# A change to a kernel

A Trainium2 kernel in Tile for eight cores. Each change is traced through the code before it is run; then its result is given, and at the end why.

## The inputs

From the reference program:

~~~python
kernel_name = 'mk_conv_attn_hybrid_d2_conv_nchw512_r4_6087c5'
~~~

The reference program's inputs, by name, type and shape, before any split over the cores:

~~~text
x: bfloat16 [32, 128, 32, 32]
L0_conv_gn_w: bfloat16 [128]
L0_conv_gn_b: bfloat16 [128]
L0_conv_qkv_w: bfloat16 [384, 128]
L0_conv_qkv_b: bfloat16 [384]
L0_conv_proj_w: bfloat16 [128, 128]
L0_conv_proj_b: bfloat16 [128]
L1_attn_in_proj_w: bfloat16 [384, 128]
L1_attn_in_proj_b: bfloat16 [384]
L1_attn_out_w: bfloat16 [128, 128]
L1_attn_out_b: bfloat16 [128]
L1_attn_ln1_g: bfloat16 [128]
L1_attn_ln1_b: bfloat16 [128]
L1_attn_w1: bfloat16 [512, 128]
L1_attn_b1: bfloat16 [512]
L1_attn_w2: bfloat16 [128, 512]
L1_attn_b2: bfloat16 [128]
L1_attn_ln2_g: bfloat16 [128]
L1_attn_ln2_b: bfloat16 [128]
L1_ffn_kernel: bfloat16 [128, 128]
L1_ffn_bias: bfloat16 [128]
L1_ffn_input_scale: bfloat16 [1]
L1_ffn_kernel_scale: bfloat16 [1]
L1_ffn_output_grad_scale: bfloat16 [1]
~~~

## The kernel

This version passes the check below.

~~~python
import numpy as np
import ml_dtypes
from concourse import mybir
import concourse.bass as bass
from concourse.kernels.custom_comms.mesh import tile_mesh_allgather_device
from concourse.libnrt import ArmIdentity, get_dma_mask_from_physical
F32 = mybir.dt.float32
BF = mybir.dt.bfloat16
U16 = mybir.dt.uint16
I32 = mybir.dt.int32
A = mybir.AluOpType
AF = mybir.ActivationFunctionType
ET = mybir.EngineType
AX = mybir.AxisListType
NB = 4
CH = 512
def input_shard_spec():
    return {"x": (("core_a", "core_b", "hbm"), None, None, None)}
GAP = 2
LIVE = 8
PACE = 3
HEAD = 18
LAM = 1.0
HOLD = 1200
ALT = 100
HALVED = set()
PIECES3 = [(NB - 1, 0, 512), (NB - 1, 512, 1024)]
WARM = (8, 2, 1, 2)
RC_MAX = 1e25
RC_MIN = 1e-25
def _const_arrays():
    bf = ml_dtypes.bfloat16
    ident = np.eye(128, dtype=np.float32)
    cen = ident - 1.0 / 128
    sel = np.zeros((128, 2, 32), np.float32)
    for s in range(2):
        sel[:, s, 16 * s:16 * s + 16] = 1.0 / 128
    sc = np.zeros((128, 8), np.float32)
    for g in range(8):
        sc[16 * g, g] = 1.0
    cb = np.concatenate([ident, cen, sel.reshape(128, 64), sc], axis=1).astype(bf)
    grp = np.kron(np.eye(32), np.full((4, 4), 0.25)).astype(np.float32)
    c = np.arange(128)
    me = (((c >> 4) & 1) == 0).astype(np.float32)
    cf = np.concatenate([grp, me[:, None], 1 - me[:, None]], axis=1).astype(np.float32)
    return cb, cf
class Model:
    def __init__(self):
        self.e = {"pe": 0.0, "act": 0.0, "dve": 0.0, "pool": 0.0}
        self.t = 0.0
        self.out = 0.0
        self.slots = {"G": [0.0] * 8}
        self.used = []
        self.pool = True
    def begin(self, t):
        self.t = self.out = t
        self.used = []
    def slot(self, kind):
        q = self.slots[kind]
        f = q.pop(0)
        f = f if f < 1e11 else self.e["pe"] + 900
        q.append(1e12)
        self.e["pe"] = max(self.e["pe"], f)
        self.used.append((kind, q, len(q) - 1))
    def pe(self, cost):
        self.e["pe"] = max(self.e["pe"], self.t) + cost
    def op(self, eng, cost, after="pe"):
        t0 = max(self.t, self.e["pe"] + 170) if after == "pe" else self.out
        self.e[eng] = max(self.e[eng], t0) + cost
        self.out = max(self.out, self.e[eng] + 60)
    def fin(self, eng, cost):
        return max(self.e[eng], max(self.t, self.e["pe"] + 170)) + cost
    def end(self):
        self.out = max(self.out, self.e["pe"])
        for k, q in self.slots.items():
            for i, v in enumerate(q):
                if v == 1e12:
                    q[i] = self.out
        return self.out
def kernel(tc, ins, outs):
    nc = tc.nc
    out = outs[0]
    PS = bass.MemoryType.PSUM
    arms = {ArmIdentity(k, n=128).logical: ArmIdentity(k, n=128) for k in range(128)}
    cb_np, cf_np = _const_arrays()
    cb_d = nc.inline_tensor(cb_np, name="cst_bf")
    cf_d = nc.inline_tensor(cf_np, name="cst_f")
    M = Model()
    from contextlib import ExitStack
    with ExitStack() as es:
        P = lambda name, bufs, **k: es.enter_context(tc.tile_pool(name=name, bufs=bufs, **k))
        wp = P("wp", 1)
        bigp = P("big", 3)
        sl = P("sl", 1)
        class Sel:
            def __init__(self, pool):
                self.pool = pool
            def tile(self, shape, dt, tag, name, **k):
                if not safe[0]:
                    return self.pool.tile(shape, dt, tag=tag, name=name, **k)
                tag = {"zsq1": "zsq", "zsq2": "zsq", "zsq3": "zsq", "zsq4": "zsq", "z2": "z", "z3": "z", "z4": "z",
                       "aT": "zsq", "y": "q", "qE512": "zsq", "Pn": "hh", "sd": "hh", "y2": "On", "t2": "u", "yq": "k", "qw512": "xh"}.get(tag, tag)
                return sl.tile(shape, dt, tag="s" + tag, name="s" + name)
        safe = [False]
        big = Sel(bigp)
        wk = Sel(P("wk", 2))
        sm = Sel(P("sm", 4))
        psG = P("psG", 8, space=PS)
        V, S, T, GP = nc.vector, nc.scalar, nc.tensor, nc.gpsimd
        def G(shape=(128, 512), dt=F32):
            M.slot("G")
            return psG.tile(list(shape), dt, tag="G", name="g")
        def mm(o, l, r, start=True, stop=True):
            n = 1
            for d in r.shape[1:]:
                n *= d
            M.pe(max(25, n * 0.515))
            T.matmul(o, l, r, start=start, stop=stop)
        def tr(o, i):
            M.pe(66)
            T.transpose(o, i, ident)
        def evac(o, p, bias=None, relu=False):
            n = 1
            for d in o.shape[1:]:
                n *= d
            ca, cd = 50 + .83 * n + (94 if bias is not None else 0), 64 + 1.04 * n + (60 if bias is not None else 0)
            if M.fin("act", ca) <= M.fin("dve", cd):
                M.op("act", ca)
                if bias is None:
                    S.copy(o, p)
                else:
                    S.activation(o, p, AF.Relu if relu else AF.Identity, bias=bias)
            else:
                M.op("dve", cd)
                if bias is None:
                    V.tensor_copy(o, p)
                elif relu:
                    V.tensor_scalar(o, p, bias, 0.0, A.add, A.max)
                else:
                    V.tensor_scalar(o, p, bias, None, A.add)
        def tt(o, a, b, op):
            w = o.shape[-1] / 512
            fp = max(M.e["pool"], M.out) + 50 + 1060 * w
            fd = max(M.e["dve"], M.out) + (1 + LAM) * (60 + 300 * w)
            if fp < fd and M.pool and not safe[0]:
                M.op("pool", 50 + 1060 * w, "out")
                GP.tensor_tensor(o, a, b, op)
            else:
                M.op("dve", 60 + 300 * w, "out")
                V.tensor_tensor(o, a, b, op)
        def evac_sq(z, zsq, p, bias):
            w = z.shape[-1] / 512
            cd, ca, cs, cp = 120 + 540 * w, 144 + 427 * w, 60 + 300 * w, 50 + 1060 * w
            d0, a0 = M.fin("dve", cd), M.fin("act", ca)
            z0 = min(a0, d0) + 60
            zc = ca if a0 <= d0 else cd
            both = max(a0, d0) + LAM * (ca + cd)
            sdve = max(M.e["dve"] if a0 <= d0 else d0, z0) + cs + LAM * (zc + cs)
            spool = max(M.e["pool"], z0) + cp + LAM * zc if M.pool else 1e15
            if safe[0] or both < min(sdve, spool):
                M.op("dve", cd)
                V.tensor_scalar(z, p, bias, None, A.add)
                M.op("act", ca)
                S.activation(zsq, p, AF.Square, bias=bias)
            else:
                evac(z, p, bias)
                if spool < sdve:
                    M.op("pool", cp, "out")
                    GP.tensor_tensor(zsq, z, z, A.mult)
                else:
                    M.op("dve", cs, "out")
                    V.tensor_tensor(zsq, z, z, A.mult)
        S.preload_act_table_set("natural_log_exp_and_others")
        xs = [wp.tile([128, 1024], BF, name=f"xs{b}") for b in range(NB)]
        cb = wp.tile([128, 328], BF, name="cb")
        cf = wp.tile([128, 130], F32, name="cf")
        wqkv = wp.tile([128, 3, 128], BF, name="wqkv")
        rowsg = wp.tile([32, 128], BF, name="rowsg")
        V.memset(rowsg[:], 0.0)
        rows0 = wp.tile([32, 128], BF, name="rows0")
        rows1 = wp.tile([32, 128], BF, name="rows1")
        V.memset(rows0[:], 0.0)
        V.memset(rows1[:], 0.0)
        wpr = wp.tile([128, 128], BF, name="wpr")
        xv = [ins["x"][b].rearrange("c h w -> c (h w)") for b in range(NB)]
        dm = wp.tile([128, 512], BF, name="dm")
        V.memset(dm[:], 0.0)
        nc.sync.dma_start(out=xs[0][:, 0:512], in_=xv[0][:, 0:512])
        nc.scalar.dma_start(out=xs[0][:, 512:1024], in_=xv[0][:, 512:1024])
        nc.sync.dma_start(out=wqkv[:], in_=ins["L0_conv_qkv_w"].rearrange("(t o) c -> o t c", t=3))
        nc.sync.dma_start(out=cf[:], in_=cf_d[:])
        nc.scalar.dma_start(out=cb[:], in_=cb_d[:])
        nc.gpsimd.dma_start(out=rowsg[0:1, :], in_=ins["L0_conv_gn_w"].rearrange("(t c) -> t c", t=1))
        nc.gpsimd.dma_start(out=rowsg[1:2, :], in_=ins["L0_conv_gn_b"].rearrange("(t c) -> t c", t=1))
        nc.sync.dma_start(out=wpr[:], in_=ins["L0_conv_proj_w"][:, :])
        ri = {"L0_conv_gn_w": 0, "L0_conv_gn_b": 1}
        def load_rows(tile, src, engs):
            r0 = 0
            for i, (nm, n) in enumerate(src):
                ri[nm] = r0
                engs[i % len(engs)].dma_start(out=tile[r0:r0 + n, :], in_=ins[nm].rearrange("(t c) -> t c", t=n))
                r0 += n
        load_rows(rows0, [("L0_conv_qkv_b", 3), ("L0_conv_proj_b", 1)], [nc.gpsimd])
        nc.sync.dma_start(out=xs[1][:], in_=xv[1])
        win = wp.tile([128, 3, 128], BF, name="win")
        wo = wp.tile([128, 128], BF, name="wo")
        w1 = wp.tile([128, 4, 128], BF, name="w1")
        w2 = wp.tile([128, 512], BF, name="w2")
        wf = wp.tile([128, 128], BF, name="wf")
        scb = wp.tile([128, 2], BF, name="scb")
        nc.sync.dma_start(out=win[:], in_=ins["L1_attn_in_proj_w"].rearrange("(t o) c -> o t c", t=3))
        load_rows(rows1, [("L1_attn_in_proj_b", 3), ("L1_attn_out_b", 1), ("L1_attn_ln1_g", 1), ("L1_attn_ln1_b", 1),
                          ("L1_attn_b1", 4), ("L1_attn_b2", 1), ("L1_attn_ln2_g", 1), ("L1_attn_ln2_b", 1), ("L1_ffn_bias", 1)],
                  [nc.gpsimd, nc.sync])
        nc.sync.dma_start(out=wo[:], in_=ins["L1_attn_out_w"][:, :])
        nc.sync.dma_start(out=w1[:], in_=ins["L1_attn_w1"].rearrange("(t o) c -> o t c", t=4))
        nc.sync.dma_start(out=w2[:], in_=ins["L1_attn_w2"][:, :])
        nc.sync.dma_start(out=wf[:], in_=ins["L1_ffn_kernel"][:, :])
        nc.gpsimd.dma_start(out=scb[:, 0:1], in_=ins["L1_ffn_input_scale"].rearrange("(a b) -> a b", a=1).to_broadcast([128, 1]))
        nc.gpsimd.dma_start(out=scb[:, 1:2], in_=ins["L1_ffn_kernel_scale"].rearrange("(a b) -> a b", a=1).to_broadcast([128, 1]))
        for b in range(2, NB):
            nc.sync.dma_start(out=xs[b][:], in_=xv[b])
        ident = cb[:, 0:128]
        cen = cb[:, 128:256]
        grp = cf[:, 0:128]
        me, mo = cf[:, 128:129], cf[:, 129:130]
        def sel(s):
            return cb[:, 256 + 32 * s:288 + 32 * s]
        ones = wp.tile([128, 1], BF, name="ones")
        V.memset(ones[:], 1.0)
        epsc = wp.tile([128, 1], F32, name="epsc")
        V.memset(epsc[:], 1e-5)
        sel8 = wp.tile([128, 8, 128], BF, name="sel8")
        rcall = wp.tile([128, 2 * NB, 36], F32, name="rcall")
        cols = {}
        def columns(rows, key):
            pc = G((128, 32), BF)
            tc.keep_in_program_order(T.transpose(pc[:], rows[:], cb[0:32, 0:32]))
            colb = wp.tile([128, 32], BF, name="colb" + key)
            colf = wp.tile([128, 32], F32, name="colf" + key)
            tc.keep_in_program_order(V.tensor_copy(colf[:], pc[:]))
            if key != "g":
                V.tensor_copy(colb[:], pc[:])
            cols[key] = (colb, colf)
        def ck(nm):
            return "g" if "_gn_" in nm else "0" if nm.startswith("L0") else "1"
        def cB(nm, k=0, n=1):
            return cols[ck(nm)][0][:, ri[nm] + k:ri[nm] + k + n]
        def cF(nm, k=0, n=1):
            return cols[ck(nm)][1][:, ri[nm] + k:ri[nm] + k + n]
        scale0 = 128.0 ** -0.5
        W = {}
        gnst = [None] * NB
        def gnstats(b):
            st = sm.tile([128, 12], F32, tag="st", name="st")
            V.bn_stats(st[:, 0:6], xs[b][:, 0:512])
            V.bn_stats(st[:, 6:12], xs[b][:, 512:1024])
            mv = sm.tile([128, 2], F32, tag="mv", name="mv")
            V.bn_aggr(mv[:], st[:])
            V.scalar_tensor_tensor(mv[:, 1:2], mv[:, 0:1], mv[:, 0:1], mv[:, 1:2], A.mult, A.add)
            M.op("dve", 1450, "out")
            gnst[b] = mv
        gnc = [None] * NB
        gpr = [None] * NB
        vts = [None] * NB
        pts = {}
        def gn(b):
            mv = gnst[b]
            pm = G((128, 2))
            mm(pm[:], grp, mv[:])
            gm = sm.tile([128, 2], F32, tag="gm", name="gm")
            V.tensor_copy(gm[:], pm[:])
            ng = sm.tile([128, 1], F32, tag="ng", name="ng")
            V.scalar_tensor_tensor(ng[:], gm[:, 0:1], gm[:, 0:1], gm[:, 1:2], A.mult, A.subtract)
            M.op("dve", 200)
            rl = sm.tile([128, 1], F32, tag="rl", name="rl")
            S.activation(rl[:], ng[:], AF.Ln, bias=epsc[:], scale=-1.0)
            S.activation(rl[:], rl[:], AF.Exp, scale=-0.5)
            M.op("act", 340, "out")
            gw = cF("L0_conv_gn_w")
            mw = sm.tile([128, 1], F32, tag="mw", name="mw")
            V.tensor_scalar(mw[:], gm[:, 0:1], gw, -1.0, A.mult, A.mult)
            bbb = sm.tile([128, 1], BF, tag="bbb", name="bbb")
            V.tensor_scalar(bbb[:], mw[:], rl[:], cF("L0_conv_gn_b"), A.mult, A.add)
            L = sm.tile([128, 128], BF, tag="L", name="L")
            V.tensor_scalar(L[:], W["g0f"][:], rl[:], gw, A.mult, A.mult)
            asc = sm.tile([128, 1], F32, tag="asc", name="asc")
            V.tensor_scalar(asc[:], rl[:], W["gws"][:], None, A.mult)
            M.op("dve", 800, "out")
            yield
            g = big.tile([128, 1024], BF, tag="gp", name="gp")
            ps = [G(), G()]
            pb = G((128, 2))
            mm(pb[:, 0:1], W["g0b"][:], bbb[:])
            mm(ps[0][:], L[:], xs[b][:, 0:512])
            mm(pb[:, 1:2], W["r0b"][:], bbb[:])
            mm(ps[1][:], L[:], xs[b][:, 512:1024])
            be = sm.tile([128, 1], F32, tag="be", name="be")
            V.tensor_scalar(be[:], pb[:, 0:1], W["bqk"][:], asc[:], A.add, A.mult)
            M.op("dve", 150)
            V.tensor_scalar(g[:, 0:512], ps[0][:], asc[:], be[:], A.mult, A.add)
            M.op("dve", 660)
            S.activation(g[:, 512:1024], ps[1][:], AF.Identity, bias=be[:], scale=asc[:])
            M.op("act", 660)
            c1 = sm.tile([128, 1], F32, tag="c1", name="c1")
            V.tensor_scalar(c1[:], pb[:, 1:2], W["c0"][:], None, A.add)
            M.op("dve", 130)
            gnc[b] = c1
            gpr[b] = g
            yield
            yield from gn_v(b, rl)
        def gn_v(b, rl):
            R = sm.tile([128, 128], BF, tag="R", name="R")
            V.tensor_scalar(R[:], W["r0f"][:], rl[:], cF("L0_conv_gn_w"), A.mult, A.mult)
            vt = big.tile([128, 8, 129], BF, tag="vt", name="vt")
            (V if safe[0] else GP).memset(vt[:, :, 128:129], 1.0)
            for h in range(2):
                p = G()
                for j in range(4):
                    m = h * 4 + j
                    mm(p[:, j * 128:(j + 1) * 128], xs[b][:, m * 128:(m + 1) * 128], R[:])
                evac(vt[:, h * 4:(h + 1) * 4, 0:128], p[:].rearrange("p (j c) -> p j c", j=4))
                if h == 0:
                    yield
            vts[b] = vt
        def start0():
            pin = tc.keep_in_program_order
            xb = xs[0]
            pd = G()
            def warm(k, n=512):
                for _ in range(k):
                    pin(T.matmul(pd[:, 0:n], dm[:, 0:128], dm[:, 0:n], start=True, stop=True))
            def pm(o, l, r):
                pin(T.matmul(o, l, r, start=True, stop=True))
            warm(WARM[0])
            st = sm.tile([128, 12], F32, tag="st", name="st")
            pin(V.bn_stats(st[:, 0:6], xb[:, 0:512]))
            pin(V.bn_stats(st[:, 6:12], xb[:, 512:1024]))
            mv = sm.tile([128, 2], F32, tag="mv", name="mv")
            pin(V.bn_aggr(mv[:], st[:]))
            pin(V.scalar_tensor_tensor(mv[:, 1:2], mv[:, 0:1], mv[:, 0:1], mv[:, 1:2], A.mult, A.add))
            pq = G((128, 128))
            pm(pq[:], wqkv[:, 0, :], wqkv[:, 1, :])
            g0f = wp.tile([128, 128], F32, name="g0f")
            g0b = wp.tile([128, 128], BF, name="g0b")
            pin(S.copy(g0f[:], pq[:]))
            pin(S.copy(g0b[:], pq[:]))
            warm(WARM[1], 256)
            pgr = G((128, 2))
            pm(pgr[:], grp, mv[:])
            columns(rowsg, "g")
            pt = G((128, 128), BF)
            pin(T.transpose(pt[:], wpr[:], ident))
            wprT = wp.tile([128, 128], BF, name="wprT")
            pin(S.copy(wprT[:], pt[:]))
            gm = sm.tile([128, 2], F32, tag="gm", name="gm")
            pin(V.tensor_copy(gm[:], pgr[:]))
            ng = sm.tile([128, 1], F32, tag="ng", name="ng")
            pin(V.scalar_tensor_tensor(ng[:], gm[:, 0:1], gm[:, 0:1], gm[:, 1:2], A.mult, A.subtract))
            rl = sm.tile([128, 1], F32, tag="rl", name="rl")
            pin(S.activation(rl[:], ng[:], AF.Ln, bias=epsc[:], scale=-1.0))
            pin(S.activation(rl[:], rl[:], AF.Exp, scale=-0.5))
            gw = cF("L0_conv_gn_w")
            mw = sm.tile([128, 1], F32, tag="mw", name="mw")
            pin(V.tensor_scalar(mw[:], gm[:, 0:1], gw, -1.0, A.mult, A.mult))
            gws = wp.tile([128, 1], F32, name="gws")
            pin(V.tensor_scalar(gws[:], gw, scale0, None, A.mult))
            columns(rows0, "0")
            pr = G((128, 128))
            pm(pr[:], wqkv[:, 2, :], wprT[:])
            pk = G((128, 2))
            pm(pk[:, 0:1], wqkv[:, 1, :], cB("L0_conv_qkv_b", 0))
            pm(pk[:, 1:2], wprT[:], cB("L0_conv_qkv_b", 2))
            bbb = sm.tile([128, 1], BF, tag="bbb", name="bbb")
            pin(S.activation(bbb[:], mw[:], AF.Identity, bias=cF("L0_conv_gn_b"), scale=rl[:]))
            L = sm.tile([128, 128], BF, tag="L", name="L")
            pin(V.tensor_scalar(L[:], g0f[:], rl[:], gw, A.mult, A.mult))
            asc = sm.tile([128, 1], F32, tag="asc", name="asc")
            pin(V.tensor_scalar(asc[:], rl[:], gws[:], None, A.mult))
            bqk = wp.tile([128, 1], F32, name="bqk")
            pin(V.tensor_copy(bqk[:], pk[:, 0:1]))
            warm(WARM[2], 256)
            pb = G((128, 2))
            ps = [G(), G()]
            pm(pb[:, 0:1], g0b[:], bbb[:])
            pm(ps[0][:], L[:], xb[:, 0:512])
            pm(ps[1][:], L[:], xb[:, 512:1024])
            be = sm.tile([128, 1], F32, tag="be", name="be")
            pin(V.tensor_scalar(be[:], pb[:, 0:1], bqk[:], asc[:], A.add, A.mult))
            g = big.tile([128, 1024], BF, tag="gp", name="gp")
            pin(V.tensor_scalar(g[:, 0:256], ps[0][:, 0:256], asc[:], be[:], A.mult, A.add))
            pin(S.activation(g[:, 256:512], ps[0][:, 256:512], AF.Identity, bias=be[:], scale=asc[:]))
            pin(V.tensor_scalar(g[:, 512:1024], ps[1][:], asc[:], be[:], A.mult, A.add))
            r0f = wp.tile([128, 128], F32, name="r0f")
            r0b = wp.tile([128, 128], BF, name="r0b")
            pin(S.copy(r0f[:], pr[:]))
            pin(S.copy(r0b[:], pr[:]))
            warm(WARM[3], 256)
            gpr[0] = g
            W.update(g0f=g0f, g0b=g0b, gws=gws, wprT=wprT, r0f=r0f, r0b=r0b, bqk=bqk)
            M.e.update(pe=6200.0, act=6500.0, dve=6900.0)
            return pb, pk, bbb, rl
        def start0_v(pb, pk, bbb, rl):
            mm(pb[:, 1:2], W["r0b"][:], bbb[:])
            c0 = wp.tile([128, 1], F32, name="c0")
            V.tensor_scalar(c0[:], pk[:, 1:2], cF("L0_conv_proj_b"), None, A.add)
            c1 = sm.tile([128, 1], F32, tag="c1", name="c1")
            V.tensor_scalar(c1[:], pb[:, 1:2], c0[:], None, A.add)
            M.op("dve", 260)
            W["c0"] = c0
            gnc[0] = c1
            yield from gn_v(0, rl)
        def score0(b, c):
            PT = big.tile([128, 8, 512], BF, tag="PT", name="PT", bufs=3)
            pts[b, c] = PT
            if safe[0]:
                for n in range(4):
                    n0 = c * 512 + n * 128
                    ph = [G(), G()]
                    mx = sm.tile([128, 2], F32, tag="mx0", name="mx0")
                    for h in range(2):
                        mm(ph[h][:], gpr[b][:, n0:n0 + 128], xs[b][:, h * 512:(h + 1) * 512])
                        V.tensor_reduce(mx[:, h:h + 1], ph[h][:], op=A.max, axis=AX.X)
                    V.tensor_scalar(mx[:, 0:1], mx[:, 0:1], mx[:, 1:2], -1.0, A.max, A.mult)
                    Pn = wk.tile([128, 1024], BF, tag="Pn", name="Pn")
                    for h in range(2):
                        S.activation(Pn[:, h * 512:(h + 1) * 512], ph[h][:], AF.Exp, bias=mx[:, 0:1])
                    p = G((128, 8, 128), BF)
                    for m in range(8):
                        tr(p[:, m, :], Pn[:, m * 128:(m + 1) * 128])
                    V.tensor_copy(PT[:, :, n * 128:(n + 1) * 128], p[:])
                return
            for m in range(0, 8, 2):
                for h in range(2):
                    p = G()
                    mm(p[:], xs[b][:, (m + h) * 128:(m + h + 1) * 128], gpr[b][:, c * 512:(c + 1) * 512])
                    S.activation(PT[:, m + h, :], p[:], AF.Exp)
                    M.op("act", 478)
                yield
        def prep():
            GP.tensor_copy(sel8[:], cb[:, 320:328].unsqueeze(2).to_broadcast([128, 8, 128]))
            M.op("pool", 1000, "out")
            columns(rows1, "1")
            pw = G((128, 384), BF)
            for t in range(3):
                tr(pw[:, t * 128:(t + 1) * 128], win[:, t, :])
            winT = wp.tile([128, 384], BF, name="winT")
            evac(winT[:], pw[:])
            yield
            pw = G((128, 384))
            mm(pw[:], cen, winT[:])
            wq = wp.tile([128, 128], BF, name="wq")
            V.tensor_scalar(wq[:], pw[:, 0:128], 0.25, None, A.mult)
            wkv = wp.tile([128, 256], BF, name="wkv")
            evac(wkv[:], pw[:, 128:384])
            bq = wp.tile([128, 1], F32, name="bq")
            V.tensor_scalar(bq[:], cF("L1_attn_in_proj_b", 0), 0.25, None, A.mult)
            M.op("dve", 300, "out")
            yield
            pw = G((128, 512), BF)
            for t in range(4):
                tr(pw[:, t * 128:(t + 1) * 128], w1[:, t, :])
            w1T = wp.tile([128, 512], BF, name="w1T")
            evac(w1T[:], pw[:])
            pw = G((128, 128))
            mm(pw[:], wo[:], cen)
            cwo = wp.tile([128, 128], BF, name="cwo")
            evac(cwo[:], pw[:])
            yield
            w1g = wp.tile([128, 512], BF, name="w1g")
            V.tensor_scalar(w1g[:], w1T[:], cF("L1_attn_ln1_g"), None, A.mult)
            pw = G((128, 4))
            for t in range(4):
                mm(pw[:, t:t + 1], w1T[:, t * 128:(t + 1) * 128], cB("L1_attn_ln1_b"))
            b1e = wp.tile([128, 4], F32, name="b1e")
            V.tensor_tensor(b1e[:], pw[:], cF("L1_attn_b1", 0, 4), A.add)
            tmp = sm.tile([128, 1], BF, tag="tmpb", name="tmpb")
            V.tensor_scalar(tmp[:], cF("L1_attn_b2"), cF("L1_attn_ln1_b"), None, A.add)
            pw = G((128, 4))
            mm(pw[:, 0:1], cen, cB("L1_attn_out_b"), True, False)
            mm(pw[:, 0:1], cwo[:], cB("L1_attn_in_proj_b", 2), False, True)
            mm(pw[:, 1:2], cen, tmp[:])
            mm(pw[:, 2:3], cen, cB("L1_attn_ln2_b"))
            cz = wp.tile([128, 3], F32, name="cz")
            V.tensor_copy(cz[:], pw[:, 0:3])
            M.op("dve", 600)
            yield
            pw = G()
            for t in range(4):
                mm(pw[:, t * 128:(t + 1) * 128], w2[:, t * 128:(t + 1) * 128], cen)
            cw2 = wp.tile([128, 512], BF, name="cw2")
            evac(cw2[:], pw[:])
            cg1 = wp.tile([128, 128], BF, name="cg1")
            V.tensor_scalar(cg1[:], cen, cF("L1_attn_ln1_g"), None, A.mult)
            bfin = wp.tile([128, 1], F32, name="bfin")
            V.tensor_scalar(bfin[:], cF("L1_ffn_bias"), cF("L1_attn_ln2_b"), None, A.add)
            M.op("dve", 300)
            yield
            sc = wp.tile([128, 2], F32, name="sc")
            V.tensor_copy(sc[:], scb[:])
            s2 = wp.tile([128, 2], F32, name="s2")
            V.tensor_tensor(s2[:, 0:1], sc[:, 0:1], sc[:, 0:1], A.mult)
            V.tensor_scalar(s2[:, 1:2], s2[:, 0:1], 1e-5, None, A.mult)
            sin = wp.tile([128, 1], F32, name="sin")
            V.scalar_tensor_tensor(sin[:], sc[:, 0:1], -1.0, sc[:, 0:1], A.mult, A.max)
            isk = wp.tile([128, 1], F32, name="isk")
            V.reciprocal(isk[:], sc[:, 1:2])
            ky = wp.tile([128, 128], BF, name="ky")
            V.tensor_scalar(ky[:], wf[:], isk[:], None, A.mult)
            kq = wp.tile([128, 128], BF, name="kq")
            quant(kq[:], ky[:], [128, 128])
            kqs = wp.tile([128, 128], BF, name="kqs")
            V.tensor_scalar(kqs[:], kq[:], sin[:], sc[:, 1:2], A.mult, A.mult)
            M.op("dve", 1000, "out")
            W.update(wq=wq, wk=wkv[:, 0:128], wv=wkv[:, 128:256], bq=bq, cwo=cwo, cz=cz, w1g=w1g, b1e=b1e,
                     cw2=cw2, cg1=cg1, g2=cF("L1_attn_ln2_g"), bfin=bfin, s2=s2, kq=kqs)
        def quant(o, y, shape):
            E = wk.tile(shape, BF, tag="qE" + str(shape[1]), name="qE")
            V.tensor_scalar(E[:].bitcast(U16), y.bitcast(U16), 0x7F80, None, A.bitwise_and)
            V.tensor_scalar(E[:], E[:], 2.0 ** -6, 24.0, A.max, A.mult)
            M.op("dve", 410, "out")
            w_ = wk.tile(shape, BF, tag="qw" + str(shape[1]), name="qw")
            tt(w_[:], y, E[:], A.add)
            tt(w_[:], w_[:], E[:], A.subtract)
            V.tensor_scalar(o, w_[:], 448.0, -448.0, A.min, A.max)
            M.op("dve", 205, "out")
        def ln_apply(o, z, zsq, eps=None, scl=1.0, g=None):
            n = z.shape[-1]
            pv = G((128, 64))
            for s in range(2):
                for j in range(4):
                    c = (j * 128 + s * 64) if n == 512 else j * 64
                    M.pe(10)
                    T.matmul(pv[32 * j:32 * j + 32, :], sel(s), zsq[:, c:c + 64], start=s == 0, stop=s == 1)
            rs = sm.tile([128, 64], F32, tag="rs", name="rs")
            S.activation(rs[:], pv[:], AF.Ln, bias=epsc[:] if eps is None else eps, scale=scl)
            M.op("act", 200)
            rb = sm.tile([128, 64], BF, tag="rb", name="rb")
            S.activation(rb[:], rs[:], AF.Exp, scale=-0.5)
            M.op("act", 105, "out")
            yield
            pbc = G((128, n))
            for q in range(n // 64):
                mm(pbc[:, q * 64:(q + 1) * 64], sel8[:, q * 512 // n, :], rb[:])
            w = n / 512
            fa = M.fin("dve", 70 + 535 * w)
            fc = M.fin("act", 50 + 428 * w) + 60
            fb = min(max(M.e["dve"], fc) + 60 + 300 * w, max(M.e["pool"], fc) + 50 + 1060 * w)
            if fb + ALT < fa and not safe[0]:
                rbc = wk.tile([128, n], BF, tag="rbc", name="rbc")
                if g is None:
                    S.copy(rbc[:], pbc[:])
                else:
                    S.activation(rbc[:], pbc[:], AF.Copy, scale=g)
                M.op("act", 50 + 428 * w + (0 if g is None else 94))
                tt(o, z, rbc[:], A.mult)
            elif g is None:
                V.tensor_tensor(o, pbc[:], z, A.mult)
                M.op("dve", 70 + 535 * w)
            else:
                V.scalar_tensor_tensor(o, pbc[:], g, z, A.mult, A.mult)
                M.op("dve", 70 + 535 * w)
            yield
        def av0(b, c, On, rc0):
            for h in range(2):
                p = G((128, 2, 129))
                for jj in range(2):
                    n = h * 2 + jj
                    for m in range(8):
                        mm(p[:, jj, :], pts[b, c][:, m, n * 128:(n + 1) * 128], vts[b][:, m, :], m == 0, m == 7)
                rc = rc0[:, h * 2:h * 2 + 2].unsqueeze(2)
                V.reciprocal(rc, p[:, :, 128:129])
                V.tensor_tensor(On[:, h * 2:h * 2 + 2, :], p[:, :, 0:128], rc.to_broadcast([128, 2, 128]), A.mult)
                M.op("dve", 420)
                yield
        osb = [wp.tile([128, 1024], BF, name=f"osb{b}") for b in range(NB)]
        v1s = [wp.tile([128, 4, 8, 17], BF, name=f"v1_{i}") for i in range(4)]
        for v1 in v1s:
            GP.memset(v1[:, :, :, 16:17], 1.0)
        def stageC(b, c):
            tk = slice(c * CH, (c + 1) * CH)
            rc0 = rcall[:, b * 2 + c, :]
            yield from score0(b, c)
            On = wk.tile([128, 4, 128], BF, tag="On", name="On")
            yield from av0(b, c, On, rc0)
            t = wk.tile([128, CH], BF, tag="t", name="t", bufs=LIVE)
            p = G()
            on_pe = M.e["dve"] - M.e["act"] > 500
            if on_pe:
                mm(p[:], ident, xs[b][:, tk], True, False)
            for j in range(4):
                mm(p[:, j * 128:(j + 1) * 128], On[:, j, :], ident, j == 0 and not on_pe, j == 3)
            if on_pe:
                S.activation(t[:], p[:], AF.Identity, bias=gnc[b][:])
                M.op("act", 571)
            else:
                V.scalar_tensor_tensor(t[:], p[:], gnc[b][:], xs[b][:, tk], A.add, A.add)
                M.op("dve", 660)
            yield
            p = G()
            mm(p[:], cen, t[:])
            zsq = wk.tile([128, CH], BF, tag="zsq1", name="zsq")
            S.activation(zsq[:], p[:], AF.Square)
            M.op("act", 478)
            u = wk.tile([128, CH], BF, tag="u", name="u", bufs=4)
            yield
            yield from ln_apply(u[:], t[:], zsq)
            q = wk.tile([128, CH], BF, tag="q", name="q")
            p = G()
            mm(p[:], W["wq"][:], u[:])
            evac(q[:], p[:], W["bq"][:])
            k = wk.tile([128, CH], BF, tag="k", name="k")
            p = G()
            mm(p[:], W["wk"], u[:])
            evac(k[:], p[:])
            q2 = wk.tile([128, 2, CH], BF, tag="q2", name="q2")
            V.tensor_scalar(q2[:, 0, :], q[:], me, None, A.mult)
            V.tensor_scalar(q2[:, 1, :], q[:], mo, None, A.mult)
            M.op("dve", 460, "out")
            yield
            if safe[0]:
                v1 = wk.tile([128, 4, 8, 17], BF, tag="v1", name="v1")
                V.memset(v1[:, :, :, 16:17], 1.0)
            else:
                v1 = v1s[(b * 2 + c) % 4]
            p = G()
            for j in range(4):
                mm(p[:, j * 128:(j + 1) * 128], u[:, j * 128:(j + 1) * 128], W["wv"])
            evac(v1[:, :, :, 0:16], p[:].rearrange("p (b h d) -> p b h d", b=4, h=8))
            yield
            pe = wk.tile([128, 4, 256], BF, tag="pe", name="pe")
            if safe[0]:
                for r in range(4):
                    p = G((128, 256))
                    for bl in range(4):
                        for w in range(4):
                            t0 = bl * 128 + w * 32
                            for j in range(2):
                                c0_ = bl * 64 + j * 32
                                T.matmul(p[32 * w:32 * w + 32, c0_:c0_ + 32], q2[32 * r:32 * r + 32, j, t0:t0 + 32],
                                         k[32 * r:32 * r + 32, t0:t0 + 32], start=True, stop=True)
                    sv = p[:].rearrange("p (g k) -> p g k", g=8)
                    mx = sm.tile([128, 8, 1], F32, tag="mx1", name="mx1")
                    V.tensor_reduce(mx[:, :, 0], sv, op=A.max, axis=AX.X)
                    d = wk.tile([128, 8, 32], F32, tag="sd", name="sd")
                    V.tensor_tensor(d[:], sv, mx[:].to_broadcast([128, 8, 32]), A.subtract)
                    eb = wk.tile([128, 256], BF, tag="eb", name="eb")
                    S.activation(eb[:], d[:].rearrange("p g k -> p (g k)"), AF.Exp)
                    V.transpose(pe[:, r, :], eb[:])
            for rp in range(0 if safe[0] else 2):
                ph = [G((128, 256)), G((128, 256))]
                for bl in range(4):
                    for w in range(4):
                        for rr in range(2):
                            r = rp * 2 + rr
                            t0 = bl * 128 + w * 32
                            M.pe(8)
                            T.matmul(ph[rr][32 * w:32 * w + 32, bl * 64:bl * 64 + 64].rearrange("p (j q) -> p j q", j=2),
                                     k[32 * r:32 * r + 32, t0:t0 + 32], q2[32 * r:32 * r + 32, :, t0:t0 + 32],
                                     start=True, stop=True)
                for rr in range(2):
                    S.activation(pe[:, rp * 2 + rr, :], ph[rr][:], AF.Exp)
                    M.op("act", 265)
                yield
            at = wk.tile([128, 4, 128], BF, tag="at", name="at")
            for wpi in range(2):
                ph = [G((128, 8, 17)), G((128, 8, 17))]
                for h in range(8):
                    for bl in range(4):
                        for ww in range(2):
                            w = wpi * 2 + ww
                            q0 = bl * 64 + (h % 2) * 32
                            M.pe(5)
                            T.matmul(ph[ww][32 * bl:32 * bl + 32, h, :], pe[32 * w:32 * w + 32, h // 2, q0:q0 + 32],
                                     v1[32 * w:32 * w + 32, bl, h, :], start=True, stop=True)
                for ww in range(2):
                    w = wpi * 2 + ww
                    rc = rc0[:, 4 + 8 * w:12 + 8 * w].unsqueeze(2)
                    V.reciprocal(rc, ph[ww][:, :, 16:17])
                    V.tensor_tensor(at[:, w, :].rearrange("p (h d) -> p h d", h=8), ph[ww][:, :, 0:16],
                                    rc.to_broadcast([128, 8, 16]), A.mult)
                    M.op("dve", 310)
                yield
            p = G((128, 4, 128), BF)
            for w in range(4):
                tr(p[:, w, :], at[:, w, :])
            aT = wk.tile([128, CH], BF, tag="aT", name="aT")
            ao, ai = aT[:].rearrange("p (b w q) -> p w b q", b=4, w=4), p[:].rearrange("p w (b q) -> p w b q", b=4)
            if M.fin("act", 478) + ALT < M.fin("dve", 335):
                S.copy(ao, ai)
                M.op("act", 478)
            else:
                V.tensor_copy(ao, ai)
                M.op("dve", 335)
            yield
            if (b, c) in HALVED and not safe[0]:
                mid[b, c] = (u, aT, t)
            else:
                yield from tail(b, c, u, aT, t, 0, CH)
        mid = {}
        def tail(b, c, u, aT, t, lo, n):
            tk = slice(c * CH + lo, c * CH + lo + n)
            us, ts = u[:, lo:lo + n], t[:, lo:lo + n]
            h = "" if n == CH else "h"
            def tl(tag, bufs=2):
                return wk.tile([128, n], BF, tag=tag + h, name=tag, **({"bufs": bufs} if n == CH else {}))
            p = G((128, n))
            mm(p[:], cen, us, True, False)
            mm(p[:], W["cwo"][:], aT[:, lo:lo + n], False, True)
            z, zsq = tl("z2"), tl("zsq2")
            evac_sq(z[:], zsq[:], p[:], W["cz"][:, 0:1])
            xh = tl("xh", 3)
            yield
            yield from ln_apply(xh[:], z[:], zsq)
            hh = wk.tile([128, 4, n], BF, tag="hh" + h, name="hh")
            for f in range(4):
                p = G((128, n))
                mm(p[:], W["w1g"][:, f * 128:(f + 1) * 128], xh[:])
                evac(hh[:, f, :], p[:], W["b1e"][:, f:f + 1], True)
                if f % 2:
                    yield
            p = G((128, n))
            mm(p[:], W["cg1"][:], xh[:], True, False)
            for f in range(4):
                mm(p[:], W["cw2"][:, f * 128:(f + 1) * 128], hh[:, f, :], False, f == 3)
            z, zsq = tl("z3"), tl("zsq3")
            evac_sq(z[:], zsq[:], p[:], W["cz"][:, 1:2])
            y2 = tl("y2")
            yield
            yield from ln_apply(y2[:], z[:], zsq, g=W["g2"])
            t2 = tl("t2", 3)
            M.begin(M.t)
            tt(t2[:], y2[:], ts, A.add)
            yield
            p = G((128, n))
            mm(p[:], cen, t2[:])
            z, zsq = tl("z4"), tl("zsq4")
            evac_sq(z[:], zsq[:], p[:], W["cz"][:, 2:3])
            y = tl("y")
            yield
            yield from ln_apply(y[:], z[:], zsq, eps=W["s2"][:, 1:2], scl=W["s2"][:, 0:1])
            yq = tl("yq")
            M.begin(M.t)
            quant(yq[:], y[:], [128, n])
            yield
            p = G((128, n))
            mm(p[:], W["kq"][:], yq[:])
            V.scalar_tensor_tensor(osb[b][:, tk], p[:], W["bfin"][:], t2[:], A.add, A.add)
            M.op("dve", 120 + 540 * n / 512)
        recv = [nc.dram_tensor(f"recv{b}", [7, 128, 1024], BF) for b in range(NB)]
        sall = [nc.dram_tensor(f"sall{b}", [8, 128, 1024], BF) for b in range(NB)]
        recv_s = wp.tile([128, 7, 512], BF, name="recv_s")
        def rv(b, q, lo, hi):
            q = slice(0, 7) if q is None else q - 1
            return recv_s[:, q, lo - 512:hi - 512] if b == NB - 1 and lo >= 512 else recv[b][q, :, lo:hi]
        fmine = wp.tile([128, 16], BF, name="fmine")
        fall = wp.tile([128, 8, 16], BF, name="fall")
        fi = wp.tile([1, 1], I32, name="fi")
        pieces = [(b, 0, 1024) for b in range(NB - 2)] + [(NB - 2, 0, 512), (NB - 2, 512, 1024)] + PIECES3
        with tc.collective(replica_groups=[list(range(8))], shared_outs=[r[:] for r in recv] + [recv_s[:], fall[:]], sems=len(pieces) + 1) as cc:
            def send(i):
                b, lo, hi = pieces[i]
                for arm in tc.SwitchCoreId([ET.Pool, ET.SP], n=128):
                    r = arm.logical % 8
                    if r:
                        dst = arms[arm.logical - r]
                        cc.remote_dma(rv(b, r, lo, hi), osb[b][:, lo:hi], remote_sem=cc.sems[i], pid=dst.pa.pnc,
                                      routing_id=arm.pa.rid, dma_engine_mask=get_dma_mask_from_physical(arm.pa.phys, dst.pa.phys))
                    else:
                        if i == 0:
                            cc.wait_entry_barrier(synchronizes=[])
                        n = sum(bin(get_dma_mask_from_physical(arms[arm.logical + q].pa.phys, arm.pa.phys)).count("1") for q in range(1, 8))
                        ov = lambda q: out[4 * q + b].rearrange("c h w -> c (h w)")[:, lo:hi]
                        nc.sync.dma_start(out=ov(0), in_=osb[b][:, lo:hi])
                        cc.wait_inc(cc.sems[i], n, acquire=[rv(b, None, lo, hi)])
                        src = rv(b, None, lo, hi)
                        if src.tensor.name != recv_s[:].tensor.name:
                            src = src.rearrange("q c f -> c q f")
                        nc.sync.dma_start(out=out.rearrange("(q b) c h w -> b c q (h w)", b=NB)[b, :, 1:8, lo:hi], in_=src)
            flags = {}
            def flag():
                f = wp.tile([128, 2], F32, name="fl")
                V.tensor_reduce(f[:, 0:1], rcall[:], op=A.max, axis=AX.XY)
                V.tensor_reduce(f[:, 1:2], rcall[:], op=A.min, axis=AX.XY)
                V.tensor_scalar(f[:, 0:1], f[:, 0:1], RC_MAX, None, A.is_gt)
                V.tensor_scalar(f[:, 1:2], f[:, 1:2], RC_MIN, None, A.is_lt)
                V.tensor_tensor(fmine[:], f[:, 0:1].to_broadcast([128, 16]), f[:, 1:2].to_broadcast([128, 16]), A.max)
                M.op("dve", 1200, "out")
                cc.remote_dma_broadcast_einops(fall[:], fmine[:], remote_sem=cc.sems[len(pieces)], repeat="R p f -> S p R f")
            def flag_in():
                cc.wait_inc(cc.sems[len(pieces)], 16, acquire=[fall[:]])
                p = G((1, 128))
                mm(p[:], ones[:], fall[:].rearrange("p r f -> p (r f)"))
                fm = wp.tile([1, 1], F32, name="fm")
                V.tensor_reduce(fm[:], p[:], op=A.max, axis=AX.X)
                V.tensor_copy(fi[:], fm[:])
                M.op("dve", 300)
            class Job:
                def __init__(self, kind, b, c, gen, kind0="G"):
                    self.kind, self.b, self.c, self.gen = kind, b, c, gen
                    self.ready, self.idx, self.need = 0.0, 0, kind0
            sent = 0
            fin = set()
            queue = []
            def flush(now):
                while queue and queue[0][1] + HOLD < now:
                    send(queue.pop(0)[0])
            def step(j):
                nonlocal sent
                M.begin(j.ready)
                try:
                    j.need = next(j.gen) or "G"
                    j.idx += 1
                    j.ready = M.end()
                    return True
                except StopIteration:
                    M.end()
                    j.idx = 10 ** 6
                    if j.kind == "C" and (j.b, j.c) in mid:
                        for lo in (0, 256):
                            x = Job("T", j.b, j.c, tail(j.b, j.c, *mid[j.b, j.c], lo, 256))
                            x.ready, x.idx, x.lo = M.out, HEAD, lo
                            cj.append(x)
                        cj.remove(j)
                        j.kind = "H"
                    if j.kind in "CT":
                        for x in range(4 if j.kind == "C" else 2):
                            fin.add((j.b, j.c * 4 + x + (j.lo // 128 if j.kind == "T" else 0)))
                        while sent < len(pieces):
                            b, lo, hi = pieces[sent]
                            if all((b, x) in fin for x in range(lo // 128, hi // 128)):
                                queue.append((sent, M.out))
                                sent += 1
                            else:
                                break
                    return False
            M.begin(0.0)
            s0v = start0()
            M.end()
            g0 = Job("N", 0, 0, start0_v(*s0v))
            cj = [Job("C", b, c, stageC(b, c)) for b in range(NB) for c in range(2)]
            for j in cj:
                j.ready = M.e["pe"]
            step(cj[0])
            while step(g0):
                pass
            pj = Job("P", 0, 0, prep())
            pj.ready = M.e["pe"]
            gj = {b: Job("N", b, 0, gn(b)) for b in range(1, NB)}
            stats = [1]
            gdone = {0}
            pdone = False
            while any(j.idx < 10 ** 6 for j in cj):
                cand = []
                nlive = sum(0 < j.idx < 10 ** 6 for j in cj)
                for i, j in enumerate(cj):
                    if j.idx >= 10 ** 6:
                        continue
                    if j.b not in gdone:
                        continue
                    if j.idx == 0 and (nlive >= LIVE or (i >= 3 and cj[i - 3].idx < 6)):
                        continue
                    if i and j.kind == "C" and cj[i - 1].idx < j.idx + GAP:
                        continue
                    if j.kind == "T" and any(x.kind == "C" and x.idx < j.idx + GAP for x in cj):
                        continue
                    if j.idx >= 8 and not pdone:
                        continue
                    cand.append((min(i, 7) * PACE + j.idx, j))
                for b, j in gj.items():
                    if j.idx < 10 ** 6 and b < stats[0] and b - 1 in gdone and cj[2 * b - 2].idx >= 1:
                        cand.append((2 * b * PACE - 6 + j.idx, j))
                if not pdone and cj[0].idx >= 2:
                    cand.append((2 + j.idx, pj))
                def start(j):
                    return max(j.ready, M.e["pe"], M.slots[j.need][0])
                s0 = min(start(j) for _, j in cand)
                pri, j = min((x for x in cand if start(x[1]) <= s0 + 150), key=lambda x: x[0])
                M.pool = sum(x.idx < 10 ** 6 for x in cj) > 2
                while stats[0] < NB and cj[0].idx >= 2 and gj[stats[0]].b <= len(gdone):
                    b = stats[0]
                    M.begin(M.e["pe"])
                    gnstats(b)
                    gj[b].ready = M.end()
                    stats[0] += 1
                flush(M.e["pe"])
                alive = step(j)
                if j.kind in "CTH" and not flags and all(x.idx >= 16 for x in cj):
                    flags[0] = True
                    M.begin(j.ready)
                    flag()
                    M.end()
                if all(x.idx == 10 ** 6 for x in cj):
                    flush(1e12)
                if j.kind in "CTH" and len(flags) == 1 and cj[-1].idx >= 27:
                    flags[1] = True
                    M.begin(j.ready)
                    flag_in()
                    M.end()
                if not alive and j.kind == "N":
                    gdone.add(j.b)
                if not alive and j.kind == "P":
                    pdone = True
        bad = nc.values_load(fi[0:1, 0:1], engines=[ET.PE, ET.Activation, ET.DVE, ET.Pool, ET.SP], min_val=0, max_val=128,
                             skip_runtime_bounds_check_because="only compared with zero")
        with tc.If(bad > 0):
            safe[0] = True
            for b in range(NB):
                M.begin(0.0)
                gnstats(b)
                for _ in gn(b):
                    pass
                for c in range(2):
                    for _ in stageC(b, c):
                        pass
                tile_mesh_allgather_device(tc, sall[b][:], osb[b][:], "R p f -> S R p f", replica_groups=[list(range(8))])
                for q in range(8):
                    nc.scalar.dma_start(out=out[4 * q + b].rearrange("c h w -> c (h w)"), in_=sall[b][q])
~~~

## The check

Each version is built for the chip and then run in the instruction-level simulator with its race detector on. The run must end, and the outputs must be finite and agree with the reference within bounds. A version can fail by a data race, a semaphore race, a deadlock, NaN or inf, wrong values, a read of memory that it has not written, or a refusal by the build. The simulator fills memory that was never written with NaN and refuses most reads of bytes that still belong to an earlier tile. Tile gives a tile its slot at its first write; tiles of one tag take their slots in the order in which the code first writes them, while other ready work may be reordered; a deadlock over slots is found when the kernel is built. The race detector takes semaphore waits and drains, with what follows from them, as order. Queue order serves between TensorE's matmuls and transposes, except in the row-tile case below; on another engine it does not order a compute instruction's write after an earlier compute instruction's read, whatever the distance. It also counts as data races, when nothing orders them, two engines on one PSUM bank and 32-partition quadrant, reads included; two matmuls from different row tiles of one tiling mode into one bank and quadrant; and two Pool instructions in which different Q7 cores both read or both write the same 16 partitions, the cores being counted from each operand's start partition. A wait on an engine's compute instruction covers its earlier compute instructions. Most reads of SBUF or PSUM bytes last written under another tensor's name are refused, padding included.

## Change 1, to the kernel above

~~~diff
--- before.py
+++ after.py
@@ -25,7 +25,7 @@
 ALT = 100
 HALVED = set()
 PIECES3 = [(NB - 1, 0, 512), (NB - 1, 512, 1024)]
-WARM = (8, 2, 1, 2)
+WARM = (8, 2, 0, 0)
 RC_MAX = 1e25
 RC_MIN = 1e-25
 def _const_arrays():
@@ -175,22 +175,19 @@
         cb = wp.tile([128, 328], BF, name="cb")
         cf = wp.tile([128, 130], F32, name="cf")
         wqkv = wp.tile([128, 3, 128], BF, name="wqkv")
-        rowsg = wp.tile([32, 128], BF, name="rowsg")
-        V.memset(rowsg[:], 0.0)
-        rows0 = wp.tile([32, 128], BF, name="rows0")
-        rows1 = wp.tile([32, 128], BF, name="rows1")
-        V.memset(rows0[:], 0.0)
-        V.memset(rows1[:], 0.0)
+        rowsg = wp.tile([2, 128], BF, name="rowsg")
+        dm = wp.tile([128, 512], BF, name="dm")
+        tc.keep_in_program_order(V.memset(dm[:], 0.0))
+        rows0 = wp.tile([4, 128], BF, name="rows0")
+        rows1 = wp.tile([15, 128], BF, name="rows1")
         wpr = wp.tile([128, 128], BF, name="wpr")
         xv = [ins["x"][b].rearrange("c h w -> c (h w)") for b in range(NB)]
-        dm = wp.tile([128, 512], BF, name="dm")
-        V.memset(dm[:], 0.0)
         nc.sync.dma_start(out=xs[0][:, 0:512], in_=xv[0][:, 0:512])
         nc.scalar.dma_start(out=xs[0][:, 512:1024], in_=xv[0][:, 512:1024])
         nc.sync.dma_start(out=wqkv[:], in_=ins["L0_conv_qkv_w"].rearrange("(t o) c -> o t c", t=3))
         nc.sync.dma_start(out=cf[:], in_=cf_d[:])
         nc.scalar.dma_start(out=cb[:], in_=cb_d[:])
-        nc.gpsimd.dma_start(out=rowsg[0:1, :], in_=ins["L0_conv_gn_w"].rearrange("(t c) -> t c", t=1))
+        tc.keep_in_program_order(nc.gpsimd.dma_start(out=rowsg[0:1, :], in_=ins["L0_conv_gn_w"].rearrange("(t c) -> t c", t=1)))
         nc.gpsimd.dma_start(out=rowsg[1:2, :], in_=ins["L0_conv_gn_b"].rearrange("(t c) -> t c", t=1))
         nc.sync.dma_start(out=wpr[:], in_=ins["L0_conv_proj_w"][:, :])
         ri = {"L0_conv_gn_w": 0, "L0_conv_gn_b": 1}
@@ -234,10 +231,11 @@
         rcall = wp.tile([128, 2 * NB, 36], F32, name="rcall")
         cols = {}
         def columns(rows, key):
-            pc = G((128, 32), BF)
-            tc.keep_in_program_order(T.transpose(pc[:], rows[:], cb[0:32, 0:32]))
-            colb = wp.tile([128, 32], BF, name="colb" + key)
-            colf = wp.tile([128, 32], F32, name="colf" + key)
+            n = rows.shape[0]
+            pc = G((128, n), BF)
+            tc.keep_in_program_order(T.transpose(pc[:], rows[:], cb[0:n, 0:n]))
+            colb = wp.tile([128, n], BF, name="colb" + key)
+            colf = wp.tile([128, n], F32, name="colf" + key)
             tc.keep_in_program_order(V.tensor_copy(colf[:], pc[:]))
             if key != "g":
                 V.tensor_copy(colb[:], pc[:])
@@ -253,7 +251,7 @@
         gnst = [None] * NB
         def gnstats(b):
             st = sm.tile([128, 12], F32, tag="st", name="st")
-            V.bn_stats(st[:, 0:6], xs[b][:, 0:512])
+            tc.keep_in_program_order(V.bn_stats(st[:, 0:6], xs[b][:, 0:512]))
             V.bn_stats(st[:, 6:12], xs[b][:, 512:1024])
             mv = sm.tile([128, 2], F32, tag="mv", name="mv")
             V.bn_aggr(mv[:], st[:])
@@ -345,18 +343,18 @@
             g0b = wp.tile([128, 128], BF, name="g0b")
             pin(S.copy(g0f[:], pq[:]))
             pin(S.copy(g0b[:], pq[:]))
-            warm(WARM[1], 256)
             pgr = G((128, 2))
             pm(pgr[:], grp, mv[:])
+            gm = sm.tile([128, 2], F32, tag="gm", name="gm")
+            pin(V.tensor_copy(gm[:], pgr[:]))
+            ng = sm.tile([128, 1], F32, tag="ng", name="ng")
+            pin(V.scalar_tensor_tensor(ng[:], gm[:, 0:1], gm[:, 0:1], gm[:, 1:2], A.mult, A.subtract))
             columns(rowsg, "g")
+            warm(WARM[1], 256)
             pt = G((128, 128), BF)
             pin(T.transpose(pt[:], wpr[:], ident))
             wprT = wp.tile([128, 128], BF, name="wprT")
             pin(S.copy(wprT[:], pt[:]))
-            gm = sm.tile([128, 2], F32, tag="gm", name="gm")
-            pin(V.tensor_copy(gm[:], pgr[:]))
-            ng = sm.tile([128, 1], F32, tag="ng", name="ng")
-            pin(V.scalar_tensor_tensor(ng[:], gm[:, 0:1], gm[:, 0:1], gm[:, 1:2], A.mult, A.subtract))
             rl = sm.tile([128, 1], F32, tag="rl", name="rl")
             pin(S.activation(rl[:], ng[:], AF.Ln, bias=epsc[:], scale=-1.0))
             pin(S.activation(rl[:], rl[:], AF.Exp, scale=-0.5))
@@ -381,16 +379,17 @@
             pin(V.tensor_copy(bqk[:], pk[:, 0:1]))
             warm(WARM[2], 256)
             pb = G((128, 2))
-            ps = [G(), G()]
+            ps = [G((128, 256)), G((128, 256)), G()]
             pm(pb[:, 0:1], g0b[:], bbb[:])
-            pm(ps[0][:], L[:], xb[:, 0:512])
-            pm(ps[1][:], L[:], xb[:, 512:1024])
+            pm(ps[0][:], L[:], xb[:, 0:256])
+            pm(ps[1][:], L[:], xb[:, 256:512])
+            pm(ps[2][:], L[:], xb[:, 512:1024])
             be = sm.tile([128, 1], F32, tag="be", name="be")
             pin(V.tensor_scalar(be[:], pb[:, 0:1], bqk[:], asc[:], A.add, A.mult))
             g = big.tile([128, 1024], BF, tag="gp", name="gp")
-            pin(V.tensor_scalar(g[:, 0:256], ps[0][:, 0:256], asc[:], be[:], A.mult, A.add))
-            pin(S.activation(g[:, 256:512], ps[0][:, 256:512], AF.Identity, bias=be[:], scale=asc[:]))
-            pin(V.tensor_scalar(g[:, 512:1024], ps[1][:], asc[:], be[:], A.mult, A.add))
+            pin(V.tensor_scalar(g[:, 0:256], ps[0][:], asc[:], be[:], A.mult, A.add))
+            pin(S.activation(g[:, 256:512], ps[1][:], AF.Identity, bias=be[:], scale=asc[:]))
+            pin(V.tensor_scalar(g[:, 512:1024], ps[2][:], asc[:], be[:], A.mult, A.add))
             r0f = wp.tile([128, 128], F32, name="r0f")
             r0b = wp.tile([128, 128], BF, name="r0b")
             pin(S.copy(r0f[:], pr[:]))
~~~

### Trace

1. Hunks in the diff's order.
   - `WARM` becomes `(8, 2, 0, 0)`: fewer dummy matmuls into `pd`.
   - `rowsg`, `rows0` and `rows1` shrink from 32 rows to 2, 4 and 15, and their three memsets go. `dm` moves up and its memset is pinned.
   - The first `rowsg` DMA is pinned.
   - `columns` takes `n = rows.shape[0]`; `pc`, `colb`, `colf` and the identity slice become `n` wide.
   - The first `bn_stats` of `gnstats` is pinned.
   - In `start0`, the `gm` and `ng` block moves ahead of `columns(rowsg, "g")`, and the second warm-up moves after it.
   - `ps` becomes three PSUM tiles, with the first half split into 256-column matmuls.

2. `WARM`. `warm(0, 256)` runs `range(0)`, so it emits nothing. The last use of `pd` becomes the pair after `columns(rowsg, "g")`, so `pd` is released earlier. `dm` is still written by its memset before the first `warm(WARM[0])` reads it. Nothing reads `pd`. Closed.

3. Does the transpose of `rowsg` read only written rows? The memset that covered all 32 rows is gone, so the DMAs must cover the tile. `rowsg[0:1, :]` takes `L0_conv_gn_w` and `rowsg[1:2, :]` takes `L0_conv_gn_b`; the tile has 2 rows. Both are written, and the row indices 0 and 1 in `ri` match columns 0 and 1 of `colf`. Tile makes the transpose wait for both DMAs. Closed.

4. The same for `rows0`, shape `[4, 128]`. `load_rows(rows0, [("L0_conv_qkv_b", 3), ("L0_conv_proj_b", 1)], ...)` starts at `r0 = 0`: rows 0 to 2, then row 3. The total is 4, so every row is written. `cB("L0_conv_qkv_b", 2)` reads column 2 and `cF("L0_conv_proj_b")` reads column 3, both inside 4. Closed.

5. The same for `rows1`, shape `[15, 128]`. Running `load_rows` with `r0`:
   - `L1_attn_in_proj_b`, 3: rows 0, 1, 2; `r0` is 3.
   - `L1_attn_out_b`, 1: row 3; `r0` is 4.
   - `L1_attn_ln1_g`, 1: row 4; `r0` is 5.
   - `L1_attn_ln1_b`, 1: row 5; `r0` is 6.
   - `L1_attn_b1`, 4: rows 6 to 9; `r0` is 10.
   - `L1_attn_b2`, 1: row 10; `r0` is 11.
   - `L1_attn_ln2_g`, 1: row 11; `r0` is 12.
   - `L1_attn_ln2_b`, 1: row 12; `r0` is 13.
   - `L1_ffn_bias`, 1: row 13; `r0` is 14.
   
   The DMAs write rows 0 to 13, fourteen rows. Row 14 of the tile has no writer.

6. Does any other line write row 14? The removed `V.memset(rows1[:], 0.0)` was the only other writer of `rows1`. The remaining mentions are the allocation, `load_rows` and `columns(rows1, "1")` in `prep`. No other writer exists.

7. Does any instruction read row 14? `columns` issues `T.transpose(pc[:], rows[:], cb[0:n, 0:n])` with `n = 15`. `rows[:]` covers partitions 0 to 14, 128 bf16 elements each, so the 256 bytes of row 14 are read. `prep` is the job `pj`, stepped once `cj[0].idx >= 2`, and its first step calls this. Later stages need `pdone`, so it always runs.

8. Could the unread column make this harmless? The consumers use columns up to 13, `L1_ffn_bias` being the last. The read still takes place on the TensorEngine, and the pinned `V.tensor_copy(colf[:], pc[:])` copies all 15 columns. The Trainium skill's tensor engine page describes the transpose as a matmul in transpose mode with data and an identity as operands, so partition 14 is an operand partition of the instruction. If it is evaluated as plain products, zero times NaN spreads to every column. Either way unwritten bytes are consumed. The suspicion stands.

9. Is 15 also troublesome as an odd count? The Trainium skill's PSUM page says a transpose of 2-byte elements writes pairs and an odd count zeroes the half-word after the last element. For `pc` `[128, 15]` that half-word lies past column 14 in the tile's own padded bank, and `pc[:]` reads only 15 columns. No extra harm follows from that.

10. Pins and moved lines. The `dm` memset and the `rowsg` DMA have no inputs that come from later instructions, so the pins ask nothing of later work. The pinned `bn_stats` in `gnstats` reads `xs[b]`, loaded by DMA earlier in the program. `gm` needs `pgr`, which is written just before; `ng` needs `gm`; `rl` needs `ng` and `epsc`, all earlier in program order. No back edge is created.

11. PSUM slots in `start0`, eight for tag `G`, in first-write order: `pd`, `pq`, `pgr`, `pc` of g, `pt`, `pc` of 0, `pr`, `pk`, then `pb`, `ps[0]`, `ps[1]`, `ps[2]`. Before `pb`, the last uses of `pd`, `pq`, `pgr`, the first `pc` and `pt` all lie earlier in the code, so five slots can come free for the four new tiles. `pr`, `pk`, `pb` and three `ps` make six live, below eight. No deadlock over slots.

12. The split `ps`. Columns 0:256, 256:512 and 512:1024 of `xb` feed three tiles of 256, 256 and 512 fp32 values, each at most one 2 KiB bank. The evacuations to `g` cover 0:256, 256:512 and 512:1024 without a gap. VectorE and ScalarE now read separate banks, so the split adds no bank conflict.

13. Weighing. The start-up reordering, the pins, the slots and the split hold. The one fault is `rows1`: a 15-row tile with 14 written rows, its covering memset removed, read whole by the transpose in `prep`. It is met on every schedule, whatever the data. The forecast is a read of memory that was never written; reporting as NaN on the way is the near alternative.

Verdict before the run: it reads memory that it has not written, or goes out of bounds (chance of passing: 4 in 100).

### Result

The version produced NaN or inf.

~~~text
concourse.bass_interp.WorkerFailure: Worker process crashed during simulation: 1 (exit code 1), 2 (exit code 1), 3 (exit code 1), 4 (exit code 1), 5 (exit code 1), 6 (exit code 1), 7 (exit code 1), 8 (exit code 1)
Worker 1 raised bass_rust.NonfiniteError: g_309 has 128 nan elements, 6.666666666666667%
(The other workers' errors are in this exception's `raised`, and on stderr.)
~~~

## Trying a fix

Steps 5 to 8 found this fault. The message's 6.666666666666667% is one column in fifteen: 128 nan elements of the 1920 in `pc`, a `g` tile of shape `[128, 15]`, and the nan column is row 14 of `rows1`. The repair gives `rows1` the fourteen rows that `load_rows` writes.

~~~diff
--- before.py
+++ after.py
@@ -180,5 +180,5 @@
         tc.keep_in_program_order(V.memset(dm[:], 0.0))
         rows0 = wp.tile([4, 128], BF, name="rows0")
-        rows1 = wp.tile([15, 128], BF, name="rows1")
+        rows1 = wp.tile([14, 128], BF, name="rows1")
         wpr = wp.tile([128, 128], BF, name="wpr")
         xv = [ins["x"][b].rearrange("c h w -> c (h w)") for b in range(NB)]
~~~

With 14 rows the DMAs write all of `rows1`, and the transpose, `colb` and `colf` cover columns 0 to 13, the last being `L1_ffn_bias`. `rowsg` and `rows0` already match their 2 and 4 rows. No slot is added. What remains open is a fault in the pins, the moved lines or the three `ps` tiles that the early stop hid; the trace counted six live PSUM tiles there, below eight, so a pass is likely. Chance of passing: 88 in 100.

The patched version passed the check.

The run confirms that fourteen rows are enough and that no second fault was hidden behind the first; the patched version was not run on a chip. The patch cures the fault for the check by removing the row without a writer, and it gives up no overlap and no part of the change. A memset of the 15-row tile before its DMAs would be another place to mend. The pins, the moved lines and the three `ps` tiles passed together, none tested alone.

## Why change 1 failed

The rule that decides comes from the check: memory that was never written holds NaN, and a transpose of the whole tile reads every row of it. Before the change, `V.memset(rows1[:], 0.0)` gave every row that the DMAs leave out a value. The copies in `columns` carry column 14 into `colf` and `colb`, but `cF` and `cB` read columns up to 13 only.

On a chip. Only the checker objects to this; by the code and the pages no harm to the result on a chip follows (not run).

The trace in hindsight. The trace reached the real cause. Steps 5 to 7 decided it, and they hold.

The result settles step 8's doubt, posed as "If it is evaluated as plain products": in the simulator the NaN stayed in its own column and did not spread. Step 8's conclusion that unwritten bytes are consumed did not rest on that condition. The result also settles how the fault shows: step 13 named NaN on the way only as the near alternative, and NaN is what was reported.

The patched version keeps the pins, slots and split that steps 10 to 12 cleared, and it passes with them.

To carry over. When a tile is shrunk and its covering memset removed, add up the rows its DMAs write and compare the total with the tile's height, because a transpose of the whole tile reads every row, even one whose column no later line uses.
